# Transformer layer: cross-attention, self-attention and top-2 routed expert feed-forward

A Trainium2 kernel in raw Bass, and a series of changes to it. Each change is traced through the code, then its result is given.

The kernel keeps eight tiles of 128 tokens in `res` and pipelines them over a Python loop in `r`, in which each engine has its own instruction stream. The sync and Activation queues load context, masks and weights, the Tensor engine fills PSUM banks in the order of `FILLS`, and the Activation and Vector engines empty them. Each mask tile in `mask_sb` becomes `bound`, which `softmax` combines with the scores; `attended`, `first_norm` and `second_norm` then carry the tile through both attentions. The GpSimd queue adds the bias, sends routing entries to `slots_m`, gathers the token rows they name for each expert window and scatters the results into `acc`. Explicit semaphores order all of this: a fill is counted on `filled` and its copy on `copied`, and most other buffers have a semaphore of their own.

## The inputs

The reference program's inputs, by name, type and shape:

~~~text
x: float32 [16, 64, 512]
ctx_1024: float32 [16, 1601, 512]
mask_BxSxS2_ik1: int32 [16, 64, 1601]
L0_xattn_gamma: float32 [512]
L0_xattn_beta: float32 [512]
L0_attn_W_qkv: float32 [1536, 512]
L0_attn_W_out: float32 [512, 512]
L0_ffn_router_w: float32 [8, 512]
L0_ffn_expert_w1: float32 [8, 2048, 512]
L0_ffn_expert_w2: float32 [8, 512, 2048]
~~~

## The kernel

This version passes the check below. Parts that the changes do not touch are left out, as marked.

~~~python
from contextlib import ExitStack
import concourse.bass as bass
from concourse import mybir
ALU = mybir.AluOpType
ACT = mybir.ActivationFunctionType
AX = mybir.AxisListType
F32 = mybir.dt.float32
F32R = mybir.dt.float32r
I32 = mybir.dt.int32
P = 128
BATCH, SEQ, D = 16, 64, 512
T = 1601
TILES = BATCH * SEQ // P
KC = D // P
BLK = 512
CHUNKS = -(-T // P)
T_REST = T - (CHUNKS - 1) * P
NBLK = -(-T // BLK)
EXPERTS, FFN = 8, 2048
FB = FFN // BLK
FC = FFN // P
WB, WBLK = 2 * FB, KC * BLK
TOP_K = 2
TOKENS = TILES * P
SLOTS = (TOP_K * TOKENS + EXPERTS * (P - 1)) // P
ROOM = TOKENS // P + 1
PLACES = EXPERTS * ROOM
ROW = 16
WIDTHS = (288, 320, 288, 272, 256, 248, 240, 240)
MORE = 15
WIDEST = max(WIDTHS)
KINDS = WIDTHS + (P,)
LAG = 2
RING = 4
COUNT_AT = (5, 9, 13)
UP_BANKS = 3
TURN = 7
SCALE = float(D) ** -0.5
EPS = 1e-5
MASKED = -9000000000000000.0
LIMIT = 2.0 ** 53
HUGE = 3.0e38
GUESS = float(0x5F3759DF - 2 ** 31)
ROOT_SCALE = (1024.0 / 27.0) ** 2
C_ID, C_TRI, C_ONE, C_ME, C_SPARE, C_EXP = 0, P, 2 * P, 3 * P, 3 * P + 1, 3 * P + 2
C_ROOM = C_EXP + EXPERTS
C_SLOT = C_ROOM + EXPERTS
C_END = C_SLOT + SLOTS * EXPERTS
LOADED_TURNED = 3
PV_ORDER = [NBLK - 1] + list(range(NBLK - 1))
BANKS = 4
RESTS = 2
LAST = TILES - 1
# ... lines 54 to 81 left out
FILLS = list(fill_order())
FILL = {key: i for i, key in enumerate(FILLS)}
def by_act(kind, t, n):
    if kind == "pt":
        return t == LAST - 1
    return n % 2 == 0 if kind in ("wq", "wk", "m") else kind not in ("vo", "out", "qr", "logit", "rank")
ACTS = [by_act(kind, t, n) for kind, t, n in FILLS]
def filled_at(kind, t, n=0):
    return FILL[kind, t, n] + 1
def copied_at(kind, t, n=0):
    i = FILL[kind, t, n]
    return ACTS[i], ACTS[:i + 1].count(ACTS[i])
def bank_at(kind, t, n=0):
    if kind == "wk":
        return n
    return NBLK + FILL[kind, t, n] % BANKS
def bank_before(kind, t, n=0):
    i = FILL[kind, t, n]
    return copied_at(*FILLS[i - BANKS]) if i >= BANKS else None
def scored_at(j, blk):
    return j * (NBLK - 1) + blk + 1
def summed_at(j, blk):
    return j * NBLK + PV_ORDER.index(blk) + 1
class Steps:
    def __init__(self, engine, semaphore):
        self.engine, self.semaphore, self.before, self.n = engine, semaphore, 0, 0
    def then_next(self, instruction):
        instruction.then_inc(self.semaphore, 1)
        self.n += 1
        self.engine.wait_ge(self.semaphore, self.before + self.n)
    def enter(self, turn, per_turn):
        self.start = self.before + self.n
        self.before, self.n, self.per_turn = turn * per_turn + self.start, 0, per_turn
    def leave(self, turns):
        assert self.n == self.per_turn, self.n
        self.before, self.n = self.start + turns * self.per_turn, 0
def tiles_in(width):
    return [(a, min(P, width - a)) for a in range(0, width, P)]
PER_CHUNK = [FC] * len(KINDS)
PER_BLOCK = [WB] * len(KINDS)
PER_WINDOW = [1] * len(KINDS)
PER_TILE = [len(tiles_in(width)) for width in KINDS]
PER_X = [KC] + PER_TILE[1:]
PER_THIRD = [[int(len(tiles_in(width)) > t) for width in KINDS] for t in range(3)]
PER_TURNED = [2 * int(width > 2 * P) for width in KINDS]
PER_TURNED_TILE = [len(tiles_in(width)) * int(width > 2 * P) for width in KINDS]
class Window:
    def __init__(self, kind, turn=None):
        self.kind, self.turn, self.width = kind, turn, KINDS[kind]
        self.tiles = tiles_in(self.width)
        self.turned = self.width > 2 * P
        self.par, self.ring = kind % 2, kind % 4
    def at(self, per_window, k=0):
        base = sum(per_window[:self.kind]) + k
        return base if self.turn is None else self.turn * per_window[self.kind] + base
STATIC = [Window(kind) for kind in range(EXPERTS)]
# ... lines 138 to 143 left out
def yb_of(w, t):
    return (w.at(PER_TILE, t)) % 2 if w.turn is None else 0
def adds_before(w, half):
    if w.turn is None:
        return (w.at(PER_TILE) + 1 - half) // 2
    return STATIC_ADDS[half] + (w.turn if half == 0 else 0)
STATIC_ADDS = [(sum(PER_TILE[:EXPERTS]) + 1 - half) // 2 for half in range(2)]
def y_bank(w, t):
    return UP_BANKS + 2 * w.par + t
def y_free(w):
    same = [v for v in STATIC[:w.kind] if not v.turned and (w.turned or v.par == w.par)]
    return same[-1].at(PER_TILE, len(same[-1].tiles)) if same else 0
def build(nc, x, ctx_in, ctx_turned, mask, gamma, beta, w_qkv, w_out, w_router, w1, w2, consts, acc):
    tokens_x = nc.dram_tensor("tokens_x", (TOKENS + P, D), F32, kind="Internal").ap()
    slots_m = nc.dram_tensor("slots_m", (PLACES * P, ROW), F32, kind="Internal").ap()
    with ExitStack() as stack:
        def sb(name, shape, dt=F32):
            return stack.enter_context(nc.sbuf_tensor(name, shape, dt))
        def sem(name):
            return stack.enter_context(nc.semaphore(name))
        res = sb("res", [P, TILES * D])
        cst = sb("cst", [P, C_END])
        small = sb("small", [P, 64])
# ... lines 167 to 170 left out
        with nc.sbuf_tensor("arena", [P, 45704], F32) as arena:
            pass
        with (nc.sbuf_tensor("before_raw", [P, 13312], F32), nc.sbuf_tensor("w_raw_a", [P, 6, WBLK], F32) as w_raw_a,
              nc.sbuf_tensor("w_raw_b", [P, 2, WBLK], F32) as w_raw_b):
            pass
        with (nc.sbuf_tensor("before_values", [P, 2048], F32), nc.sbuf_tensor("values_high", [P, KC, D], F32R) as values_high):
            pass
        with (nc.sbuf_tensor("before_low0", [P, 7680], F32), nc.sbuf_tensor("values_low0", [P, D], F32R) as values_low0):
            pass
        with (nc.sbuf_tensor("before_low1", [P, 40576], F32), nc.sbuf_tensor("values_low1", [P, D], F32R) as values_low1):
            pass
        with (nc.sbuf_tensor("before_low2", [P, 44680], F32), nc.sbuf_tensor("values_low2", [P, 2, D], F32R) as values_low2):
            pass
        high_c = sb("high_c", [P, 2, WBLK], F32R)
        h_ring = sb("h_ring", [P, RING, 2, WIDEST], F32R)
        yT = sb("yT", [P, KC, WIDEST])
        sb("gap", [P, 256])
        high_a = sb("high_a", [P, 2, WBLK], F32R)
        yb_space = sb("yb_space", [P, 2 * D])
        low_a = sb("low_a", [P, 6, WBLK], F32R)
        low_b = sb("low_b", [P, 2, WBLK], F32R)
        high_b = sb("high_b", [P, 4, WBLK], F32R)
        rows_space = sb("rows_space", [P, 3, D])
        sb("rows_end", [P, 128])
# ... lines 195 to 222 left out
        xrT = view(7168, KC, P)
        raw_v, raw_out = [view(4096 + i * WBLK, KC, D) for i in range(2)]
        pr, prT = own_space[:, 0:P], own_space[:, P:2 * P]
        rw_sb = own_space[:, 2 * P:].rearrange("p (k e) -> p k e", k=KC)
        mask_sb = arena[:, 8192:8192 + T].bitcast(I32)
        bound = arena[:, 9793:9793 + T]
        prob = arena[:, 11394:11394 + T]
        prob_by_row = prob[:, 0:T - T_REST].rearrange("q (b p c) -> q b c p", p=P, c=BLK // P)
        ctxb = [view(13312 + i * 4096, 2, 4, D) for i in range(NBLK - 1)]
        ctxT = [view(25600 + i * 4096, 2, KC, BLK) for i in range(NBLK - 1)]
        ctxb_last = [view(25600 + i * 4096, 2, 4, D) for i in range(NBLK - 1)]
        raw_q, raw_k = [view(17408 + i * WBLK, KC, D) for i in range(2)]
        turned_q, turned_k = [view(21504 + i * WBLK, KC, D) for i in range(2)]
        turned_v = turned_q
        probT = view(37888, CHUNKS, P)
# ... lines 238 to 263 left out
        def rt(*dims):
            n = dims[0] * (dims[1] if len(dims) == 2 else 1)
            a = route[:, at[0]:at[0] + n]
            at[0] += n
            return a.rearrange("p (a b) -> p a b", a=dims[0]) if len(dims) == 2 else a
# ... lines 269 to 287 left out
        past, weighed = rt(MORE, EXPERTS), rt(MORE, EXPERTS)
        taken, more_f = rt(MORE), rt(MORE)
        used = rt(1).bitcast(I32)
        hot_place = [rt(1) for _ in range(2)]
        more_e, more_at = rt(MORE).bitcast(I32), rt(MORE).bitcast(I32)
        assert at[0] <= 1120
        ps = stack.enter_context(nc.psum_tensor("ps", [P, 8 * BLK], F32))
        def bank(i, n=1):
            return ps[:, i * BLK:(i + n) * BLK]
        x_in, x1_in, x2_in, x_rest_in = sem("x_in"), sem("x1_in"), sem("x2_in"), sem("x_rest_in")
        id_in, cst_in, gb_in = sem("id_in"), sem("cst_in"), sem("gb_in")
        wq_in, wk_in = [[sem(f"{name}_in{k}") for k in range(KC)] for name in ("wq", "wk")]
        vo_high, xn_high, xn_split = sem("vo_high"), sem("xn_high"), sem("xn_split")
        wv_in, wo_in, rw_in = sem("wv_in"), sem("wo_in"), sem("rw_in")
        ctx_here = [sem(f"ctx_here{b}") for b in range(NBLK - 1)]
        ctx_last_here = [sem(f"ctx_last_here{b}") for b in range(NBLK - 1)]
        ctxT_here = [sem(f"ctxT_here{b}") for b in range(NBLK - 1)]
        rest_here = [sem(f"rest_here{i}") for i in range(RESTS)]
        mask_in = sem("mask_in")
        v_own, p_own = sem("v_own"), sem("p_own")
        xq_ready = sem("xq_ready")
        filled = sem("filled")
        copied = {True: sem("copied_by_act"), False: sem("copied_by_dve")}
        scored = sem("scored")
        bound_ready = sem("bound_ready")
        masked = sem("masked")
        negtop_ready = sem("negtop_ready")
# ... lines 315 to 337 left out
        raw_here = [sem(f"raw_here{j}") for j in range(WB)]
        w_high_ready, w_ready = sem("w_high_ready"), sem("w_ready")
        x_turned, x_high_ready, x_ready = sem("x_turned"), sem("x_high_ready"), sem("x_ready")
        up_done, gelu_done = sem("up_done"), sem("gelu_done")
        h_high_ready, h_ready = sem("h_high_ready"), sem("h_ready")
        down_done, first_tile_done = sem("down_done"), sem("first_tile_done")
        yT_by_act, yT_by_dve = sem("yT_by_act"), sem("yT_by_dve")
        y_turned, y_ready = sem("y_turned"), sem("y_ready")
        added = [sem(f"added{half}") for half in range(2)]
        block = stack.enter_context(nc.Block())
        def in_use(eng):
            return eng.value_load(used[0:1, :], min_val=0, max_val=MORE)
        def load_block(eng, e, j):
            w, n = (w2, j // 2) if j % 2 else (w1, j // 2)
            eng.dma_start(w_raw[j], w[bass.ds(e, 1), :, n * WBLK:(n + 1) * WBLK].rearrange("o p n -> p (o n)")
                          ).then_inc(raw_here[j], 16)
        def wait_past(eng, semaphore, value):
            if not isinstance(value, int) or value > 0:
                eng.wait_ge(semaphore, value)
        def tile_of(j):
            return res[:, j * D:(j + 1) * D]
        def runs(j):
            return 0 <= j < TILES
        def carry_waits(dve):
            dve.memset(small[:, 20:21], 0.0)
        def carry_pool_waits(pool, own, column=22):
            if not isinstance(own.before, int) or own.before + own.n >= 1:
                pool.wait_ge(own.semaphore, own.before + own.n)
            pool.tensor_tensor(small[:, column:column + 1], small[:, 21:22], small[:, 21:22], ALU.add
                               ).then_inc(own.semaphore, 1)
            own.n += 1
        def wait_copied(eng, kind, t, n=0):
            act, count = copied_at(kind, t, n)
            eng.wait_ge(copied[act], count)
        @block.sync
        def _(sp):
            def load_ctx(p, blk):
                if p == LAST:
                    sp.wait_ge(scored, scored_at(LAST, blk))
                elif p >= 1:
                    sp.wait_ge(pv_block, summed_at(p - 1, blk))
                for b in range(2):
                    sp.dma_start((ctxb_last if p == LAST else ctxb)[blk][:, b, :, :],
                                 ctx_in[2 * p + b, blk * BLK:(blk + 1) * BLK, :].rearrange("(p c) d -> p c d", p=P)
                                 ).then_inc((ctx_last_here if p == LAST else ctx_here)[blk], 16)
            def load_rest(p):
                for b in range(2):
                    sp.dma_start(rest[p % RESTS][0:T_REST, b, :], ctx_in[2 * p + b, (CHUNKS - 1) * P:T, :]
                                 ).then_inc(rest_here[p % RESTS], 16)
            def load_turned(p, blk):
                if p >= 1:
                    sp.wait_ge(scored, scored_at(p - 1, blk))
                for b in range(2):
                    sp.dma_start(ctxT[blk][:, b, :, :], ctx_turned[2 * p + b, :, LOADED_TURNED - 1 - blk, :, :]
                                 ).then_inc(ctxT_here[blk], 16)
            def load_mask(p):
                if p >= 1:
                    sp.wait_ge(bound_ready, p)
                sp.dma_start(mask_sb, mask[p * P:(p + 1) * P, :]).then_inc(mask_in, 16)
            def store_sum(t):
                act, count = copied_at("out", t)
                sp.wait_ge(copied[act], count)
                sp.dma_start(acc[t * P:(t + 1) * P, :], tile_of(t)).then_inc(acc_set, 16)
            def store_token(t):
                sp.wait_ge(xn2_ready, t + 1)
                sp.dma_start(tokens_x[t * P:(t + 1) * P, :], xr[t % 2]).then_inc(x_out[t % 2], 16)
            for raw, first, here in ((raw_q, 0, wq_in), (raw_k, KC, wk_in)):
                for k in range(KC):
                    sp.dma_start(raw[:, k, :], w_qkv[:, (first + k) * D:(first + k + 1) * D]).then_inc(here[k], 16)
            sp.dma_start(res[:, 0:D], x[0:P, :]).then_inc(x_in, 16)
            load_rest(0)
            load_mask(0)
            for blk in range(NBLK - 1):
                load_turned(0, blk)
            sp.dma_start(raw_v, w_qkv[:, 2 * WBLK:].rearrange("p (k h) -> p k h", k=KC)).then_inc(wv_in, 16)
            sp.dma_start(raw_out, w_out.rearrange("p (k h) -> p k h", k=KC)).then_inc(wo_in, 16)
            load_rest(1)
            sp.wait_ge(table_set, 1)
            sp.dma_start(slots_m.rearrange("(p s) d -> p s d", p=P), nobody).then_inc(zero_out, 16)
            load_mask(1)
            for blk in range(NBLK - 1):
                load_turned(1, blk)
            load_ctx(0, 0)
            sp.dma_start(res[:, 2 * D:3 * D], x[2 * P:3 * P, :]).then_inc(x2_in, 16)
            load_mask(2)
            sp.wait_ge(filled, filled_at("vo", 0, KC - 1))
            load_ctx(0, 1)
            load_ctx(0, 2)
            for r in range(1, TILES):
                if runs(r + 1):
                    for blk in range(NBLK - 1):
                        load_turned(r + 1, blk)
                if r == 1:
                    sp.dma_start(res[:, 3 * D:].rearrange("p (t d) -> p t d", d=D),
                                 x[3 * P:, :].rearrange("(t p) d -> p t d", p=P)).then_inc(x_rest_in, 16)
                for blk in range(NBLK - 1):
                    load_ctx(r, blk)
                    if blk == 0 and runs(r + 2):
                        load_mask(r + 2)
                if r == LAST:
                    for blk in range(NBLK - 1):
                        sp.wait_ge(pv_block, summed_at(LAST - 1, blk))
                        load_block(sp, 0, 2 * blk)
                        load_block(sp, 0, 2 * blk + 1)
                if runs(r - 2):
                    store_token(r - 2)
            sp.wait_ge(pv_block, summed_at(LAST, 0))
# ... lines 445 to 470 left out
            with sp.If(more > 0):
                with sp.Fori(0, MORE) as i:
                    with sp.If(more > i):
                        w = Window(EXPERTS, i)
                        e = sp.value_load(more_e[0:1, bass.ds(i, 1)], min_val=0, max_val=EXPERTS - 1)
                        sp.wait_ge(up_done, w.at(PER_CHUNK))
                        sp.wait_ge(down_done, w.at(PER_CHUNK))
                        for j in range(WB):
                            load_block(sp, e, j)
        @block.gpsimd
        def _(pool):
            own = Steps(pool, p_own)
            def bounds(p):
                pool.wait_ge(mask_in, p * 16 + 16)
                if p >= 1:
                    wait_copied(pool, "qr", p - 1)
                carry_pool_waits(pool, own)
                pool.tensor_scalar(bound, mask_sb, 0, MASKED - LIMIT, ALU.is_equal, ALU.mult).then_inc(bound_ready, 1)
            def add_bias(j):
                pool.wait_ge(xq_ready, j + 1)
                carry_pool_waits(pool, own)
                pool.tensor_tensor(tile_of(j), tile_of(j), bet, ALU.add).then_inc(biased, 1)
            def places_kept(t):
                pool.wait_ge(sent, t * (16 * TOP_K))
                if t < LAST:
                    pool.tensor_tensor(small[:, 40 + t:41 + t], small[:, 21:22], small[:, 21:22], ALU.add
                                       ).then_inc(places_free, 1)
            def send(t):
                par = t % 2
                if 1 <= t < LAST:
                    places_kept(t)
                pool.wait_ge(gates_ready, t + 1)
                pool.wait_ge(pos_ready, t + 1)
                carry_pool_waits(pool, own)
                for n in range(TOP_K):
                    where = bass.IndirectOffsetOnAxis(ap=pos[par][:, n:n + 1], axis=0)
                    pool.indirect_dma_start(out=slots_m, out_offset=where, in_=meta[par][:, n, :], in_offset=None
                                            ).then_inc(sent, 16)
            pool.iota(row_no, pattern=[[1, PLACES]], base=0, channel_multiplier=PLACES).then_inc(row_counted, 1)
            own.then_next(pool.memset(small[:, 21:22], 0.0))
            for n in range(2):
                pool.memset(small[:, 24 + n:25 + n], 0.0).then_inc(places_free, 1)
            bounds(0)
            pool.wait_ge(gb_in, 32)
            add_bias(0)
            bounds(1)
            pool.wait_ge(zero_out, 16)
            for r in range(1, TILES):
                add_bias(r)
                if runs(r + 1):
                    bounds(r + 1)
                if runs(r - 3):
                    send(r - 3)
            rows = Steps(pool, row_steps)
            def table(w, row, ring, here):
                n = len(w.tiles)
                pool.dma_start(ahead[ring][:, 0:n, :], slots_m[bass.ds(row, n * P), :].rearrange("(t p) d -> p t d", p=P)
                               ).then_inc(here, 16)
            def gather(w, ring):
                for t, (a, m) in enumerate(w.tiles):
                    carry_pool_waits(pool, rows, 27)
                    pool.indirect_dma_start(
                        out=xg[t][0:m, :], out_offset=None, in_=tokens_x,
                        in_offset=bass.IndirectOffsetOnAxis(ap=ahead[ring][:, t, :].bitcast(I32)[0:m, 1:2], axis=0)
                    ).then_inc(x_here[t], 16)
            def fetch(w, row):
                table(w, row, w.ring, m_here)
                pool.wait_ge(x_turned, w.at(PER_X))
                pool.wait_ge(m_here, w.at(PER_WINDOW, 1) * 16)
                gather(w, w.ring)
# ... lines 541 to 555 left out
            def add(w):
                for half in range(2):
                    wait_past(pool, added[half], adds_before(w, half) * 16)
                for t, (a, m) in enumerate(w.tiles):
                    pool.wait_ge(y_ready, w.at(PER_TILE, t + 1))
                    carry_pool_waits(pool, own)
                    pool.indirect_dma_start(
                        out=acc, out_offset=bass.IndirectOffsetOnAxis(ap=ahead[w.ring][:, t, :].bitcast(I32)[0:m, 1:2],
# ... lines 564 to 590 left out
            for half in range(2):
                pool.wait_ge(added[half], STATIC_ADDS[half] * 16)
        @block.tensor
        def _(pe):
            att_ps = bank(NBLK - 1)
            def open_fill(kind, t, n=0):
                if (prev := bank_before(kind, t, n)) is not None:
                    act, count = prev
                    pe.wait_ge(copied[act], count)
                return bank(bank_at(kind, t, n))
# ... lines 601 to 627 left out
            def turn_query(p):
                pe.wait_ge(xq_ready, p + 1)
                turn_rows("xq", p, xq)
# ... lines 631 to 649 left out
            def rest_scores(p):
                wait_copied(pe, "rest1", p)
                o = open_fill("qr", p)
                for k in range(KC):
                    for b in range(2):
# ... lines 655 to 657 left out
            def turn_prob(j):
                pe.wait_ge(exp_done, j + 1)
                for n, blk in enumerate(PV_ORDER):
                    o = open_fill("p", j, n)
                    for c in range(4 * blk, min(4 * blk + 4, CHUNKS)):
                        m = P if c < CHUNKS - 1 else T_REST
                        rows = prob_by_row[:, blk, c % 4, :] if blk < NBLK - 1 else prob[:, c * P:T]
                        mm = pe.transpose(o[0:m, (c % 4) * P:(c % 4 + 1) * P], rows, ident)
                    mm.then_inc(filled, 1)
            def sums(j, blk):
# ... lines 668 to 675 left out
                else:
                    pe.wait_ge(rest_here[j % RESTS], j // RESTS * 32 + 32)
                chunks = range(4 * blk, min(4 * blk + 4, CHUNKS))
                for c in chunks:
                    m = P if c < CHUNKS - 1 else T_REST
# ... lines 681 to 687 left out
            def turn_first(t):
                pe.wait_ge(xn_ready, t + 1)
                turn_rows("xn", t, xn)
# ... lines 691 to 716 left out
            def turn_own_probs(t):
                wait_copied(pe, "s", t)
                o = open_fill("pt", t)
                pe.transpose(o[:, 0:P], pr, ident).then_inc(filled, 1)
            def weigh(t):
                wait_copied(pe, "pt", t)
                wait_copied(pe, "u", t)
                o = open_fill("out", t)
                pe.matmul(o, prT, uu, start=True, stop=True).then_inc(filled, 1)
            def turn_second(t):
                pe.wait_ge(xn2_ready, t + 1)
                turn_rows("xr", t, xr[t % 2])
# ... lines 729 to 736 left out
            def ranks(t):
                par = t % 2
                pe.wait_ge(picked, t + 1)
                o = open_fill("rank", t)[:, 0:EXPERTS]
                pe.matmul(o, ones, cum[t], start=True, stop=False)
                pe.matmul(o, before_me, both[par], start=False, stop=True).then_inc(filled, 1)
            def first_rows():
                pe.wait_ge(masked, 2 * TILES)
# ... lines 745 to 758 left out
            def keep_busy(n, o):
                for _ in range(n):
                    pe.transpose(o[:, 0:P], ident, ident)
# ... lines 762 to 769 left out
            scores(0, 1)
            pe.wait_ge(wv_in, 16)
            for hc in range(KC):
                turn_weights("wv", raw_v, hc)
# ... lines 774 to 847 left out
            for kind, t, n in FILLS[-BANKS:]:
                wait_copied(pe, kind, t, n)
            pe.matmul(bank(6)[:, 0:EXPERTS], ones, cum[TILES], start=True, stop=True).then_inc(count_done, 1)
            keep_busy(6, bank(TURN))
            def turn_x(w, t):
# ... lines 853 to 941 left out
            with pe.If(more > 0):
                with pe.Fori(0, MORE) as i:
                    with pe.If(more > i):
# ... lines 945 to 950 left out
                        for c in range(FC - LAG, FC):
                            down(w, c)
        @block.scalar
        def _(act):
            def copy_fill(kind, t, dst, n=0, shown=None):
                act.wait_ge(filled, filled_at(kind, t, n))
                o = bank(bank_at(kind, t, n))
                act.copy(dst, shown(o) if shown else o).then_inc(copied[True], 1)
            def by_chunk(o):
                return o.rearrange("p (k t) -> p k t", k=KC)
            def copy_query(p):
                act.wait_ge(filled, filled_at("xq", p))
                act.mul(xqT, by_chunk(bank(bank_at("xq", p))), SCALE).then_inc(copied[True], 1)
            def copy_rest(p):
                for b in range(2):
                    copy_fill(f"rest{b}", p, ctxT_rest[:, b, :, :], shown=lambda o: by_chunk(o)[:, :, 0:T_REST])
# ... lines 967 to 972 left out
            def load_rest(p):
                act.wait_ge(pv_block, summed_at(p - RESTS, NBLK - 1))
                for b in range(2):
                    act.dma_start(rest[p % RESTS][0:T_REST, b, :], ctx_in[2 * p + b, (CHUNKS - 1) * P:T, :]
                                  ).then_inc(rest_here[p % RESTS], 16)
            def exps(j):
                act.wait_ge(negtop_ready, j + 1)
                nc.scalar.activation(prob, prob, ACT.Exp, bias=negtop[:, j % 2:j % 2 + 1], scale=1.0,
                                     accum_out=rowsum[:, j % 2:j % 2 + 1]).then_inc(exp_done, 1)
            def own_exps(t):
# ... lines 983 to 988 left out
                for b in range(2):
                    q = slice(64 * b, 64 * b + 64)
                    e = nc.scalar.activation(pr[q, 64 * b:64 * b + 64], o[q, 64 * b:64 * b + 64], ACT.Exp,
                                             bias=own_negtop[q, :], scale=SCALE, accum_out=own_sum[q, :])
                e.then_inc(copied[True], 1)
            def high_xn(t):
                wait_copied(act, "xn", t)
# ... lines 996 to 998 left out
            def gate_exp(t):
                act.wait_ge(ratio_set, t + 1)
                nc.scalar.activation(ratio[t % 2], ratio[t % 2], ACT.Exp).then_inc(ratio_ready, 1)
            def split_high(w, j):
                act.wait_ge(raw_here[j], w.at([1] * len(KINDS), 1) * 16)
                act.copy(w_high[j], w_raw[j]).then_inc(w_high_ready, 1)
# ... lines 1005 to 1010 left out
            act.dma_start(cst[:, C_TRI:], consts[:, C_TRI:]).then_inc(cst_in, 16)
            act.dma_start(res[:, D:2 * D], x[P:2 * P, :]).then_inc(x1_in, 16)
            act.dma_start(gam, gamma.partition_broadcast(P)).then_inc(gb_in, 16)
            act.dma_start(bet, beta.partition_broadcast(P)).then_inc(gb_in, 16)
            act.dma_start(rw_sb, w_router.rearrange("p (k e) -> p k e", k=KC)).then_inc(rw_in, 16)
            for n in range(0, KC, 2):
# ... lines 1017 to 1028 left out
            for r in range(1, TILES):
                copy_probs(r - 1)
                if runs(r - 2):
                    copy_fill("xn", r - 2, xnT, shown=by_chunk)
                    high_xn(r - 2)
                if runs(r - 3):
                    gate_exp(r - 3)
                exps(r)
                if runs(r - 2):
                    copy_fill("g", r - 2, gT, shown=by_chunk)
                if runs(r - 2):
                    own_exps(r - 2)
                    copy_fill("u", r - 2, uu)
                if runs(r + 1):
                    load_rest(r + 1)
                if runs(r + 1):
                    copy_query(r + 1)
                    copy_rest(r + 1)
                if runs(r - 2):
                    copy_fill("xr", r - 2, xrT, shown=by_chunk)
            copy_probs(LAST)
# ... lines 1050 to 1071 left out
            def gelu(w, c):
                act.wait_ge(up_done, w.at(PER_CHUNK, c + 1))
                wait_past(act, h_ready, w.at(PER_CHUNK, c - 1))
                nc.scalar.activation(hid[:, c % 2, 0:w.width], bank(c % UP_BANKS)[:, 0:w.width], ACT.Gelu).then_inc(gelu_done, 1)
            def high_h(w, c):
                act.wait_ge(gelu_done, w.at(PER_CHUNK, c + 1))
                wait_past(act, down_done, w.at(PER_CHUNK, c - RING + 1))
                act.copy(h_ring[:, c % RING, 0, 0:w.width], hid[:, c % 2, 0:w.width]).then_inc(h_high_ready, 1)
# ... lines 1080 to 1111 left out
            with act.If(more > 0):
                with act.Fori(0, MORE) as i:
                    with act.If(more > i):
# ... lines 1115 to 1118 left out
                        for c in range(FC):
                            gelu(w, c)
                            high_h(w, c)
        @block.vector
        def _(dve):
            own = Steps(dve, v_own)
            def rsqrt(variance):
                own.then_next(dve.tensor_scalar(var, variance, EPS, ROOT_SCALE, ALU.add, ALU.mult))
                own.then_next(dve.tensor_scalar(rstd.bitcast(I32), var.bitcast(I32), -0.5, GUESS, ALU.mult, ALU.add))
                own.then_next(dve.scalar_tensor_tensor(out=half, in0=rstd, scalar=rstd, in1=var,
                                                       op0=ALU.mult, op1=ALU.mult))
                own.then_next(dve.scalar_tensor_tensor(out=half, in0=half, scalar=-10.0 / 3.0, in1=half,
                                                       op0=ALU.add, op1=ALU.mult))
                own.then_next(dve.scalar_tensor_tensor(out=rstd, in0=half, scalar=5.0, in1=rstd,
                                                       op0=ALU.add, op1=ALU.mult))
                own.then_next(dve.scalar_tensor_tensor(out=half, in0=rstd, scalar=rstd, in1=var,
                                                       op0=ALU.mult, op1=ALU.mult))
                own.then_next(dve.scalar_tensor_tensor(out=rstd, in0=half, scalar=-64.0 / 3.0, in1=rstd,
                                                       op0=ALU.add, op1=ALU.mult))
# ... lines 1138 to 1141 left out
                own.then_next(dve.bn_aggr(mv, stats))
            def normalize(dst, src):
                moments(src)
                rsqrt(mv[:, 1:2])
                return dve.tensor_scalar(dst, src, mv[:, 0:1], rstd, ALU.subtract, ALU.mult)
            def copy_fill(kind, n, dst):
                dve.wait_ge(filled, filled_at(kind, 0, n))
                dve.tensor_copy(dst, bank(bank_at(kind, 0, n))).then_inc(copied[False], 1)
            def queries(p):
                dve.wait_ge((x_in, x1_in, x2_in, x_rest_in)[min(p, 3)], 16)
                if p >= 1:
                    dve.wait_ge(filled, filled_at("xq", p - 1))
                normalize(xq, tile_of(p)).then_inc(xq_ready, 1)
            def softmax(j):
                dve.wait_ge(bound_ready, j + 1)
                if j >= 1:
                    dve.wait_ge(filled, filled_at("p", j - 1, NBLK - 1))
                for a, b, blk in ((0, 2 * BLK, 1), (2 * BLK, 3 * BLK, 2)):
                    dve.wait_ge(scored, scored_at(j, blk))
                    dve.scalar_tensor_tensor(out=prob[:, a:b], in0=bound[:, a:b], scalar=LIMIT, in1=ps[:, a:b],
                                             op0=ALU.add, op1=ALU.min).then_inc(masked, 1)
                dve.wait_ge(filled, filled_at("qr", j))
                dve.scalar_tensor_tensor(out=prob[:, 3 * BLK:T], in0=bound[:, 3 * BLK:T], scalar=LIMIT,
                                         in1=bank(bank_at("qr", j))[:, 0:T_REST], op0=ALU.add, op1=ALU.min
                                         ).then_inc(copied[False], 1)
                dve.wait_ge(masked, j * 2 + 2)
                wait_copied(dve, "qr", j)
                own.then_next(dve.tensor_reduce(top, prob, AX.X, ALU.max))
                dve.tensor_scalar(negtop[:, j % 2:j % 2 + 1], top, -1.0, None, ALU.mult).then_inc(negtop_ready, 1)
            def attended(j):
                dve.wait_ge(exp_done, j + 1)
                own.then_next(dve.reciprocal(inv, rowsum[:, j % 2:j % 2 + 1]))
                dve.wait_ge(pv_block, j * NBLK + NBLK)
                moments(bank(NBLK - 1))
                own.then_next(dve.tensor_scalar(var, mv[:, 1:2], inv, inv, ALU.mult, ALU.mult))
                rsqrt(var)
                own.then_next(dve.tensor_tensor(rstd, rstd, inv, ALU.mult))
                if j == 0:
                    dve.wait_ge(filled, filled_at("vo", 0, KC - 1))
                else:
                    dve.wait_ge(filled, filled_at("xn", j - 1))
                dve.scalar_tensor_tensor(out=att, in0=bank(NBLK - 1), scalar=mv[:, 0:1], in1=gam,
                                         op0=ALU.subtract, op1=ALU.mult).then_inc(att_read, 1)
                dve.wait_ge(att_read, j + 1)
                dve.wait_ge(biased, j + 1)
                dve.scalar_tensor_tensor(out=tile_of(j), in0=att, scalar=rstd, in1=tile_of(j),
                                         op0=ALU.mult, op1=ALU.add).then_inc(res1, 1)
            def first_norm(t):
# ... lines 1190 to 1192 left out
                if t >= 1:
                    dve.wait_ge(filled, filled_at("xn", t - 1))
                normalize(xn, tile_of(t)).then_inc(xn_ready, 1)
            def tops(t):
                dve.wait_ge(filled, filled_at("s", t))
                o = bank(bank_at("s", t))
                for b in range(2):
                    q = slice(64 * b, 64 * b + 64)
                    own.then_next(dve.tensor_reduce(own_top[q, :], o[q, 64 * b:64 * b + 64], AX.X, ALU.max))
                dve.tensor_scalar(own_negtop, own_top, -SCALE, None, ALU.mult).then_inc(top_ready, 1)
            def own_sums(t):
                wait_copied(dve, "s", t)
                own.then_next(dve.reciprocal(own_inv, own_sum))
            def copy_pt(t):
                own_sums(t)
                dve.wait_ge(filled, filled_at("pt", t))
                dve.tensor_copy(prT, bank(bank_at("pt", t))[:, 0:P]).then_inc(copied[False], 1)
            def low_xn(t):
                dve.wait_ge(xn_high, t + 1)
                dve.tensor_tensor(xn_parts[:, 1, :, :], xnT, xn_parts[:, 0, :, :].bitcast(F32), ALU.subtract
                                  ).then_inc(xn_split, 1)
            def second_norm(t):
                dve.wait_ge(filled, filled_at("out", t))
                dve.scalar_tensor_tensor(out=tile_of(t), in0=bank(bank_at("out", t)), scalar=own_inv,
                                         in1=tile_of(t), op0=ALU.mult, op1=ALU.add).then_inc(copied[False], 1)
                wait_copied(dve, "out", t)
                if t >= 2:
                    dve.wait_ge(filled, filled_at("xr", t - 2))
                    dve.wait_ge(x_out[t % 2], t // 2 * 16)
                normalize(xr[t % 2], tile_of(t)).then_inc(xn2_ready, 1)
            def route_first(t):
                par = t % 2
# ... lines 1225 to 1228 left out
                for n in range(TOP_K):
# ... lines 1230 to 1232 left out
                    own.then_next(dve.scalar_tensor_tensor(out=tmp, in0=src, scalar=best[:, n:n + 1], in1=expert_key,
                                                           op0=ALU.is_equal, op1=ALU.mult))
                    own.then_next(dve.tensor_reduce(low, tmp, AX.X, ALU.min))
                    own.then_next(dve.tensor_scalar(pick[par][n], tmp, low, None, ALU.is_equal))
                    if n == 0:
                        own.then_next(dve.scalar_tensor_tensor(out=logit2, in0=pick[par][0], scalar=-HUGE, in1=logit,
# ... lines 1239 to 1260 left out
            def hot_places(t):
                par = t % 2
                dve.wait_ge(filled, filled_at("rank", t))
                own.then_next(dve.scalar_tensor_tensor(out=hot_place[par], in0=bank(bank_at("rank", t))[:, 0:1], scalar=1.0,
                                                       in1=both[par][:, 0:1], op0=ALU.add, op1=ALU.mult))
                dve.tensor_scalar(hot[par], place_no, hot_place[par], None, ALU.is_equal).then_inc(hot_ready, 1)
            def split_low(w, j):
                dve.wait_ge(w_high_ready, w.at(PER_BLOCK, j + 1))
                dve.tensor_tensor(w_low[j], w_raw[j], w_high[j].bitcast(F32), ALU.subtract).then_inc(w_ready, 1)
# ... lines 1270 to 1281 left out
            queries(0)
            for n in range(1, KC, 2):
                copy_fill("m", n, scores_w[:, n, :])
            dve.wait_ge(cst_in, 16)
            own.then_next(dve.tensor_copy(token, me))
            own.then_next(dve.tensor_scalar(room_row, room_at, float(ROOM * P) / TOKENS, None, ALU.mult))
            for p in range(EXPERTS):
                own.then_next(dve.memset(capacity[:, p:p + 1], float(WIDTHS[p])))
            queries(1)
            softmax(0)
            for n in range(KC):
                dve.wait_ge(vo_high, n + 1)
                dve.tensor_tensor(values_low[n], bank(bank_at("vo", 0, n)), values_high[:, n, :].bitcast(F32), ALU.subtract
                                  ).then_inc(copied[False], 1)
            for r in range(1, TILES):
                if runs(r - 3):
                    route_first(r - 3)
                softmax(r)
                if runs(r - 2):
                    low_xn(r - 2)
                if runs(r - 3):
                    gates(r - 3)
                    route_second(r - 3)
                if runs(r - 2):
                    tops(r - 2)
                if runs(r + 1):
                    queries(r + 1)
                if runs(r - 2):
                    copy_pt(r - 2)
                    second_norm(r - 2)
                attended(r - 1)
                first_norm(r - 1)
            route_first(LAST - 2)
            split_low(STATIC[0], 0)
            low_xn(LAST - 1)
            gates(LAST - 2)
# ... lines 1318 to 1345 left out
            def count_order():
# ... lines 1347 to 1352 left out
                own.then_next(dve.tensor_tensor(pairs, place.unsqueeze(1).to_broadcast(by_pair),
                                                slot_no[:, 0:EXPERTS, :], ALU.is_equal))
                own.then_next(dve.tensor_tensor(pairs2, pairs, expert_key.unsqueeze(1).to_broadcast(by_pair), ALU.mult))
                own.then_next(dve.tensor_reduce(order_f, pairs2, AX.X, ALU.add))
# ... lines 1357 to 1381 left out
            def count_places():
# ... lines 1383 to 1387 left out
                own.then_next(dve.scalar_tensor_tensor(out=more_f, in0=taken, scalar=float(P), in1=more_f,
                                                       op0=ALU.mult, op1=ALU.add))
                dve.tensor_scalar(more_at, more_f, base[:, 0:1], float((PLACES - 1) * P), ALU.add, ALU.min
                                  ).then_inc(more_ready, 1)
            def low_h(w, c):
                dve.wait_ge(h_high_ready, w.at(PER_CHUNK, c + 1))
                dve.tensor_tensor(h_ring[:, c % RING, 1, 0:w.width], hid[:, c % 2, 0:w.width],
                                  h_ring[:, c % RING, 0, 0:w.width].bitcast(F32), ALU.subtract).then_inc(h_ready, 1)
# ... lines 1396 to 1463 left out
def kernel(x, ctx_1024, mask_BxSxS2_ik1, L0_xattn_gamma, L0_xattn_beta, L0_attn_W_qkv, L0_attn_W_out,
# ... lines 1465 to 1477 left out
    a = {
# ... lines 1479 to 1484 left out
        "beta": np.asarray(L0_xattn_beta),
        "w_qkv": np.asarray(L0_attn_W_qkv).reshape(D, 3, KC, P).transpose(3, 1, 2, 0).reshape(P, -1),
        "w_out": np.asarray(L0_attn_W_out).reshape(D, KC, P).transpose(2, 1, 0).reshape(P, -1),
        "w_router": np.asarray(L0_ffn_router_w).reshape(EXPERTS, KC, P).transpose(2, 1, 0).reshape(P, -1),
# ... lines 1489 to 1495 left out
    args = [nc.dram_tensor(k, v.shape, mybir.dt.from_np(v.dtype), kind="ExternalInput").ap() for k, v in a.items()]
    out = nc.dram_tensor("out_0", (TOKENS + P, D), F32, kind="ExternalOutput").ap()
# ... lines 1498 to 1501 left out
~~~

## The check

Each version is built for the chip and then run in the instruction-level simulator with its race detector on. The run must end, and the outputs must be finite and agree with the reference within bounds. A version can fail by a data race (a PSUM bank conflict among them), a semaphore race, a deadlock, NaN or inf, wrong values, a read of memory that it has not written, or a refusal by the build. The simulator fills memory that was never written with NaN and refuses most reads of bytes that still belong to an earlier tile.

## Change 1, to the kernel above

~~~diff
--- before.py
+++ after.py
@@ -294,7 +294,8 @@
         ps = stack.enter_context(nc.psum_tensor("ps", [P, 8 * BLK], F32))
         def bank(i, n=1):
             return ps[:, i * BLK:(i + n) * BLK]
-        x_in, x1_in, x2_in, x_rest_in = sem("x_in"), sem("x1_in"), sem("x2_in"), sem("x_rest_in")
+        x_in, x1_in, x2_in = sem("x_in"), sem("x1_in"), sem("x2_in")
+        x_later_in = [sem(f"x_later_in{i}") for i in range(2)]
         id_in, cst_in, gb_in = sem("id_in"), sem("cst_in"), sem("gb_in")
         wq_in, wk_in = [[sem(f"{name}_in{k}") for k in range(KC)] for name in ("wq", "wk")]
         vo_high, xn_high, xn_split = sem("vo_high"), sem("xn_high"), sem("xn_split")
@@ -406,10 +407,11 @@
                     sp.dma_start(raw[:, k, :], w_qkv[:, (first + k) * D:(first + k + 1) * D]).then_inc(here[k], 16)
             sp.dma_start(res[:, 0:D], x[0:P, :]).then_inc(x_in, 16)
             load_rest(0)
+            load_turned(0, 0)
+            load_turned(0, 1)
+            sp.dma_start(raw_v, w_qkv[:, 2 * WBLK:].rearrange("p (k h) -> p k h", k=KC)).then_inc(wv_in, 16)
             load_mask(0)
-            for blk in range(NBLK - 1):
-                load_turned(0, blk)
-            sp.dma_start(raw_v, w_qkv[:, 2 * WBLK:].rearrange("p (k h) -> p k h", k=KC)).then_inc(wv_in, 16)
+            load_turned(0, 2)
             sp.dma_start(raw_out, w_out.rearrange("p (k h) -> p k h", k=KC)).then_inc(wo_in, 16)
             load_rest(1)
             sp.wait_ge(table_set, 1)
@@ -427,9 +429,8 @@
                 if runs(r + 1):
                     for blk in range(NBLK - 1):
                         load_turned(r + 1, blk)
-                if r == 1:
-                    sp.dma_start(res[:, 3 * D:].rearrange("p (t d) -> p t d", d=D),
-                                 x[3 * P:, :].rearrange("(t p) d -> p t d", p=P)).then_inc(x_rest_in, 16)
+                if runs(r + 2):
+                    sp.dma_start(tile_of(r + 2), x[(r + 2) * P:(r + 3) * P, :]).then_inc(x_later_in[r % 2], 16)
                 for blk in range(NBLK - 1):
                     load_ctx(r, blk)
                     if blk == 0 and runs(r + 2):
@@ -480,12 +481,6 @@
         @block.gpsimd
         def _(pool):
             own = Steps(pool, p_own)
-            def bounds(p):
-                pool.wait_ge(mask_in, p * 16 + 16)
-                if p >= 1:
-                    wait_copied(pool, "qr", p - 1)
-                carry_pool_waits(pool, own)
-                pool.tensor_scalar(bound, mask_sb, 0, MASKED - LIMIT, ALU.is_equal, ALU.mult).then_inc(bound_ready, 1)
             def add_bias(j):
                 pool.wait_ge(xq_ready, j + 1)
                 carry_pool_waits(pool, own)
@@ -510,15 +505,11 @@
             own.then_next(pool.memset(small[:, 21:22], 0.0))
             for n in range(2):
                 pool.memset(small[:, 24 + n:25 + n], 0.0).then_inc(places_free, 1)
-            bounds(0)
             pool.wait_ge(gb_in, 32)
             add_bias(0)
-            bounds(1)
             pool.wait_ge(zero_out, 16)
             for r in range(1, TILES):
                 add_bias(r)
-                if runs(r + 1):
-                    bounds(r + 1)
                 if runs(r - 3):
                     send(r - 3)
             rows = Steps(pool, row_steps)
@@ -1148,10 +1139,16 @@
                 dve.wait_ge(filled, filled_at(kind, 0, n))
                 dve.tensor_copy(dst, bank(bank_at(kind, 0, n))).then_inc(copied[False], 1)
             def queries(p):
-                dve.wait_ge((x_in, x1_in, x2_in, x_rest_in)[min(p, 3)], 16)
+                if p < 3:
+                    dve.wait_ge((x_in, x1_in, x2_in)[p], 16)
+                else:
+                    dve.wait_ge(x_later_in[p % 2], (p - 1) // 2 * 16)
                 if p >= 1:
                     dve.wait_ge(filled, filled_at("xq", p - 1))
                 normalize(xq, tile_of(p)).then_inc(xq_ready, 1)
+            def bounds(j):
+                dve.wait_ge(mask_in, j * 16 + 16)
+                dve.tensor_scalar(bound, mask_sb, 0, MASKED - LIMIT, ALU.is_equal, ALU.mult).then_inc(bound_ready, 1)
             def softmax(j):
                 dve.wait_ge(bound_ready, j + 1)
                 if j >= 1:
@@ -1177,6 +1174,7 @@
                 rsqrt(var)
                 own.then_next(dve.tensor_tensor(rstd, rstd, inv, ALU.mult))
                 if j == 0:
+                    dve.wait_ge(gb_in, 32)
                     dve.wait_ge(filled, filled_at("vo", 0, KC - 1))
                 else:
                     dve.wait_ge(filled, filled_at("xn", j - 1))
@@ -1288,7 +1286,9 @@
             for p in range(EXPERTS):
                 own.then_next(dve.memset(capacity[:, p:p + 1], float(WIDTHS[p])))
             queries(1)
+            bounds(0)
             softmax(0)
+            bounds(1)
             for n in range(KC):
                 dve.wait_ge(vo_high, n + 1)
                 dve.tensor_tensor(values_low[n], bank(bank_at("vo", 0, n)), values_high[:, n, :].bitcast(F32), ALU.subtract
@@ -1305,6 +1305,7 @@
                 if runs(r - 2):
                     tops(r - 2)
                 if runs(r + 1):
+                    bounds(r + 1)
                     queries(r + 1)
                 if runs(r - 2):
                     copy_pt(r - 2)
~~~

The change moves `bounds` from the GpSimd queue to the Vector queue, reorders early sync-queue loads, loads later `x` tiles singly on the two `x_later_in` semaphores, and adds a Vector wait on `gb_in`. Two things are to be checked: whether each `x_later_in` threshold in `queries` implies that its own tile has landed, and whether every `load_mask` wait on `bound_ready` can be met without a cycle.

At `r` from 1 to 5 the sync queue loads tile `r + 2` and raises `x_later_in[r % 2]` by 16: tiles 3, 5, 7 on one semaphore, 4, 6 on the other. `queries(p)` asks for `(p - 1) // 2 * 16`, that is 16, 32, 48 and 16, 32. The Trainium skill's page "DMA: Bandwidth & Descriptors" warns that two transfers in flight on one semaphore mix their counts. Here `store_token(r - 2)` closes the sync iteration by waiting for `second_norm(r - 2)`, which follows `queries(r + 1)` on the Vector queue. Tile `r + 3`, next on the semaphore of tile `r + 1`, is issued after it, so each threshold means its own tile.

`load_mask(p)` needs `bounds(p - 1)`, which needs `load_mask(p - 1)`, earlier on the sync queue. Sync waits ahead of `load_mask(r + 2)` name scores of tile `r` and sums of tile `r - 1`; the Vector asks for that mask only in iteration `r + 1`. `softmax(r)` waits on `masked` and `qr`, so its reads of `bound` end before `bounds(r + 1)`. None of these waits points forward, so no circle forms. `attended(0)` reads `gam` behind its own wait for 32 on `gb_in`.

Verdict: it passes the check.

Result: the version passed the check.

## Change 2, on top of change 1

~~~diff
--- before.py
+++ after.py
@@ -481,6 +481,12 @@
         @block.gpsimd
         def _(pool):
             own = Steps(pool, p_own)
+            def bounds(p):
+                pool.wait_ge(mask_in, p * 16 + 16)
+                if p >= 1:
+                    wait_copied(pool, "qr", p - 1)
+                carry_pool_waits(pool, own)
+                pool.tensor_scalar(bound, mask_sb, 0, MASKED - LIMIT, ALU.is_equal, ALU.mult).then_inc(bound_ready, 1)
             def add_bias(j):
                 pool.wait_ge(xq_ready, j + 1)
                 carry_pool_waits(pool, own)
@@ -505,11 +511,15 @@
             own.then_next(pool.memset(small[:, 21:22], 0.0))
             for n in range(2):
                 pool.memset(small[:, 24 + n:25 + n], 0.0).then_inc(places_free, 1)
+            bounds(0)
             pool.wait_ge(gb_in, 32)
             add_bias(0)
+            bounds(1)
             pool.wait_ge(zero_out, 16)
             for r in range(1, TILES):
                 add_bias(r)
+                if runs(r + 1):
+                    bounds(r + 1)
                 if runs(r - 3):
                     send(r - 3)
             rows = Steps(pool, row_steps)
@@ -1146,9 +1156,6 @@
                 if p >= 1:
                     dve.wait_ge(filled, filled_at("xq", p - 1))
                 normalize(xq, tile_of(p)).then_inc(xq_ready, 1)
-            def bounds(j):
-                dve.wait_ge(mask_in, j * 16 + 16)
-                dve.tensor_scalar(bound, mask_sb, 0, MASKED - LIMIT, ALU.is_equal, ALU.mult).then_inc(bound_ready, 1)
             def softmax(j):
                 dve.wait_ge(bound_ready, j + 1)
                 if j >= 1:
@@ -1286,9 +1293,7 @@
             for p in range(EXPERTS):
                 own.then_next(dve.memset(capacity[:, p:p + 1], float(WIDTHS[p])))
             queries(1)
-            bounds(0)
             softmax(0)
-            bounds(1)
             for n in range(KC):
                 dve.wait_ge(vo_high, n + 1)
                 dve.tensor_tensor(values_low[n], bank(bank_at("vo", 0, n)), values_high[:, n, :].bitcast(F32), ALU.subtract
@@ -1305,7 +1310,6 @@
                 if runs(r - 2):
                     tops(r - 2)
                 if runs(r + 1):
-                    bounds(r + 1)
                     queries(r + 1)
                 if runs(r - 2):
                     copy_pt(r - 2)
~~~

The change returns `bounds` and its calls to the GpSimd queue, and keeps the reordered loads, the `x_later_in` semaphores and the Vector wait on `gb_in`. Two things are to be checked: whether `bounds(p)` overwrites `bound` only after `softmax(p - 1)` has finished reading it, and whether `load_mask` refills `mask_sb` only after the GpSimd read that `bound_ready` counts.

On the GpSimd queue `bounds(p)` runs `wait_copied(pool, "qr", p - 1)` for every `p` from 1. `by_act` leaves `qr` to the Vector engine, so the count is on `copied[False]`. `softmax(p - 1)` reads `bound` in three pieces, columns 0 to 1024, 1024 to 1536 and 1536 to 1601, and the third instruction raises that semaphore. The Vector queue is a strict FIFO, so the other two reads lie ahead of it. `softmax(p)` in turn waits for `bound_ready` of `p + 1`. The write for tile `p` therefore falls between the two groups of readers.

`bounds(0)`, `bounds(1)` and the six calls at `r` from 1 to 6 raise `bound_ready` eight times, once per tile. A GpSimd instruction completes only when all eight cores have finished reading and writing. `load_mask(p)` waits for `p`, so `bounds(p - 1)` is done with `mask_sb`. That leaves one mask transfer in flight, and `mask_in` reaches `p * 16 + 16` only with its data. `bounds(r + 1)` needs `queries(r)` and `softmax(r)`, and neither of those needs it.

Verdict: it passes the check.

Result: the version passed the check.

## Change 3, on top of change 2

~~~diff
--- before.py
+++ after.py
@@ -1181,7 +1181,6 @@
                 rsqrt(var)
                 own.then_next(dve.tensor_tensor(rstd, rstd, inv, ALU.mult))
                 if j == 0:
-                    dve.wait_ge(gb_in, 32)
                     dve.wait_ge(filled, filled_at("vo", 0, KC - 1))
                 else:
                     dve.wait_ge(filled, filled_at("xn", j - 1))
~~~

The change deletes the Vector queue's wait on `gb_in` in `attended(0)`, while `bounds` stays on the GpSimd queue. Two things are to be checked: whether the GpSimd wait on `gb_in` precedes the `bounds(1)` whose `bound_ready` increment `softmax(1)` awaits, and whether `softmax(1)` precedes the read of `gam` in `attended(0)` on the Vector queue.

The Activation queue loads `gam` and `bet`, each raising `gb_in` by 16, so 32 is reached only when both have landed. On the GpSimd queue the printed order is `bounds(0)`, `pool.wait_ge(gb_in, 32)`, `add_bias(0)`, `bounds(1)`. The queue cannot pass the wait earlier, so the second increment of `bound_ready` comes after `gam` is complete. `bounds(0)`, ahead of the wait, supplies only the first increment.

The Vector loop at `r = 1` calls `softmax(1)`, which opens with `dve.wait_ge(bound_ready, j + 1)`, a threshold of 2. Only `bounds(1)` brings the count to 2. `attended(r - 1)`, here `attended(0)`, is called near the end of the same iteration and holds the first printed read of `gam`. The order is thus: both loads, the GpSimd wait, `bounds(1)`, the Vector wait in `softmax(1)`, the read. Later calls of `attended` follow on the same queue. In the printed lines `bet` is read only by `add_bias`, behind the GpSimd wait. Taking a wait away adds no new circle, so every read stays ordered and the queues run on.

Verdict: it passes the check.

Result: the version passed the check.

## Change 4, on top of change 1

~~~diff
--- before.py
+++ after.py
@@ -345,7 +345,7 @@
         yT_by_act, yT_by_dve = sem("yT_by_act"), sem("yT_by_dve")
         y_turned, y_ready = sem("y_turned"), sem("y_ready")
         added = [sem(f"added{half}") for half in range(2)]
-        block = stack.enter_context(nc.Block())
+        block = stack.enter_context(nc.Block(no_gpsimd_drain=True))
         def in_use(eng):
             return eng.value_load(used[0:1, :], min_val=0, max_val=MORE)
         def load_block(eng, e, j):
@@ -1174,7 +1174,6 @@
                 rsqrt(var)
                 own.then_next(dve.tensor_tensor(rstd, rstd, inv, ALU.mult))
                 if j == 0:
-                    dve.wait_ge(gb_in, 32)
                     dve.wait_ge(filled, filled_at("vo", 0, KC - 1))
                 else:
                     dve.wait_ge(filled, filled_at("xn", j - 1))
~~~

The change builds the block with `no_gpsimd_drain=True` and deletes the Vector wait on `gb_in` in `attended(0)`, with `bounds` on the Vector queue. Two things are to be checked: whether the GpSimd queue's own waits cover all its transfers before the block ends, and whether some remaining wait orders the load of `gam` before its read in `attended(0)`.

The GpSimd stream closes with `pool.wait_ge(added[half], STATIC_ADDS[half] * 16)`: 20 static tiles, 10 per half, 160 on each semaphore. Its static scatters are awaited there, so the missing drain is likely not what decides.

`act.dma_start(gam, ...)` raises `gb_in`, and with the Vector wait gone the only printed wait on it is `pool.wait_ge(gb_in, 32)` ahead of `add_bias(0)`. `bounds` runs on the Vector queue here, so `bound_ready` is the Vector's own count and brings nothing from GpSimd. Up to the first instruction of `attended(0)` that reads `gam`, the printed Vector waits are on loads of `x`, `mask_in`, `cst_in`, `scored`, `filled`, `vo_high`, `exp_done`, `pv_block` and counts that the Vector raises itself. None of them lies behind `gb_in`.

`biased`, which does, is awaited only after that instruction, for the next one. The Activation queue issued the load long before `exps`, but the Trainium skill's page "DMA: Bandwidth & Descriptors" lets only the full semaphore count stand for landed data. The read of `gam` is unordered against its load, which is a data race.

Verdict: it fails with a data race.

Result: the version failed with a data race.

~~~text
RaceCondition: Single-core race (core 0)
READ(arena) without proper synchronization with prior op WRITE(arena) that updates gb_in to 16, but this READ only waited on gb_in >= 0. The prior op is SDMA packets on HWDGE queue of Activation (qActDynamicHW) engines 0,1,2,3,4,5,6,7,8,9,10,11,12,13,14,15 (#3 on engine 0).
Prior Instruction I-6450 : ACT DMACopy out=[dt.float32@arena_set+41088:[[45704, 128], [1, 512]]] in=[dt.float32@in_gamma_set:[[0, 128], [1, 512]]] queue=qActDynamicHW mode=Copy oob_is_err=True cce_op=AluOpType.bypass single_packet=False ant_dge_precooked=True  update:S[gb_in]+=16
[cut]
~~~

## Change 5, on top of change 2

~~~diff
--- before.py
+++ after.py
@@ -345,7 +345,7 @@
         yT_by_act, yT_by_dve = sem("yT_by_act"), sem("yT_by_dve")
         y_turned, y_ready = sem("y_turned"), sem("y_ready")
         added = [sem(f"added{half}") for half in range(2)]
-        block = stack.enter_context(nc.Block())
+        block = stack.enter_context(nc.Block(no_gpsimd_drain=True))
         def in_use(eng):
             return eng.value_load(used[0:1, :], min_val=0, max_val=MORE)
         def load_block(eng, e, j):
@@ -511,15 +511,11 @@
             own.then_next(pool.memset(small[:, 21:22], 0.0))
             for n in range(2):
                 pool.memset(small[:, 24 + n:25 + n], 0.0).then_inc(places_free, 1)
-            bounds(0)
             pool.wait_ge(gb_in, 32)
             add_bias(0)
-            bounds(1)
             pool.wait_ge(zero_out, 16)
             for r in range(1, TILES):
                 add_bias(r)
-                if runs(r + 1):
-                    bounds(r + 1)
                 if runs(r - 3):
                     send(r - 3)
             rows = Steps(pool, row_steps)
@@ -1156,6 +1152,9 @@
                 if p >= 1:
                     dve.wait_ge(filled, filled_at("xq", p - 1))
                 normalize(xq, tile_of(p)).then_inc(xq_ready, 1)
+            def bounds(j):
+                dve.wait_ge(mask_in, j * 16 + 16)
+                dve.tensor_scalar(bound, mask_sb, 0, MASKED - LIMIT, ALU.is_equal, ALU.mult).then_inc(bound_ready, 1)
             def softmax(j):
                 dve.wait_ge(bound_ready, j + 1)
                 if j >= 1:
@@ -1293,7 +1292,9 @@
             for p in range(EXPERTS):
                 own.then_next(dve.memset(capacity[:, p:p + 1], float(WIDTHS[p])))
             queries(1)
+            bounds(0)
             softmax(0)
+            bounds(1)
             for n in range(KC):
                 dve.wait_ge(vo_high, n + 1)
                 dve.tensor_tensor(values_low[n], bank(bank_at("vo", 0, n)), values_high[:, n, :].bitcast(F32), ALU.subtract
@@ -1310,6 +1311,7 @@
                 if runs(r - 2):
                     tops(r - 2)
                 if runs(r + 1):
+                    bounds(r + 1)
                     queries(r + 1)
                 if runs(r - 2):
                     copy_pt(r - 2)
~~~

The change moves the `bounds` calls to the Vector queue, leaves the GpSimd definition uncalled, keeps the Vector wait on `gb_in`, and builds the block with `no_gpsimd_drain=True`. Two things are to be checked: whether each Vector `bounds` call precedes the `softmax` needing its `bound_ready` increment without a cycle through `load_mask`, and whether the GpSimd queue's own waits cover its transfers at block end.

The Vector order is `queries(1)`, `bounds(0)`, `softmax(0)`, `bounds(1)`, and then `bounds(r + 1)` after `softmax(r)` for `r` from 1 to 6. That is eight increments of `bound_ready`, each ahead of the `softmax` that needs it; the uncalled GpSimd definition adds none. `softmax(r)` waits on `masked` and on `qr`, so all three reads of `bound` are over before the next write. `load_mask(p)` needs `bounds(p - 1)`, which needs `load_mask(p - 1)`, down to `load_mask(0)`, which waits for nothing. Ahead of `load_mask(r + 2)` the sync queue waits for scores of tile `r` and sums of tile `r - 1`, while the Vector wants that mask only at `r + 1`. The chain never returns on itself. `attended(0)` has its own wait for 32 on `gb_in`.

The GpSimd stream scatters 20 static tiles and closes by waiting for 160 on each `added` semaphore, ten transfers per half. `sent` and `m_here` are awaited in `places_kept` and `fetch`. An extra window's last scatter has no printed wait, but the end of its loop is among the lines left out, so the absent drain likely uncovers none.

Verdict: it passes the check.

Result: the version passed the check.

## Change 6, on top of change 2

~~~diff
--- before.py
+++ after.py
@@ -345,7 +345,7 @@
         yT_by_act, yT_by_dve = sem("yT_by_act"), sem("yT_by_dve")
         y_turned, y_ready = sem("y_turned"), sem("y_ready")
         added = [sem(f"added{half}") for half in range(2)]
-        block = stack.enter_context(nc.Block())
+        block = stack.enter_context(nc.Block(no_gpsimd_drain=True))
         def in_use(eng):
             return eng.value_load(used[0:1, :], min_val=0, max_val=MORE)
         def load_block(eng, e, j):
@@ -1156,6 +1156,9 @@
                 if p >= 1:
                     dve.wait_ge(filled, filled_at("xq", p - 1))
                 normalize(xq, tile_of(p)).then_inc(xq_ready, 1)
+            def bounds(j):
+                dve.wait_ge(mask_in, j * 16 + 16)
+                dve.tensor_scalar(bound, mask_sb, 0, MASKED - LIMIT, ALU.is_equal, ALU.mult).then_inc(bound_ready, 1)
             def softmax(j):
                 dve.wait_ge(bound_ready, j + 1)
                 if j >= 1:
@@ -1293,7 +1296,9 @@
             for p in range(EXPERTS):
                 own.then_next(dve.memset(capacity[:, p:p + 1], float(WIDTHS[p])))
             queries(1)
+            bounds(0)
             softmax(0)
+            bounds(1)
             for n in range(KC):
                 dve.wait_ge(vo_high, n + 1)
                 dve.tensor_tensor(values_low[n], bank(bank_at("vo", 0, n)), values_high[:, n, :].bitcast(F32), ALU.subtract
~~~

The change adds a Vector `bounds` with calls for tiles 0 and 1, keeps all GpSimd `bounds` calls, and builds the block with `no_gpsimd_drain=True`. Two things are to be checked: whether the writes of `bound` by the two engines are ordered against each other and against its readers, and whether each `bound_ready` threshold in `softmax` and `load_mask` still stands for the tile it names.

Both engines now run a `bounds(0)` that reads `mask_sb` and writes `bound`. The Vector one waits only on `mask_in`; the GpSimd one waits on `mask_in` and on its own steps. Neither waits for the other, so the two writes of `bound` are unordered, which is one fault. It belongs to a Vector instruction that must read its input before it writes, and the input is already broken.

`load_mask(1)` waits for `bound_ready` of 1, meant to say that tile 0's mask has been consumed. Two instructions now raise that count for tile 0. The GpSimd queue reaches its `bounds(0)` after an `iota` and a few small memsets; the Vector comes to its own only after `queries(0)`, the `m` copies, eight memsets and `queries(1)`. The GpSimd increment alone satisfies the sync queue, which refills `mask_sb` with tile 1.

The Vector `bounds(0)` asks for `0 * 16 + 16` on `mask_in`, which tile 0's load has met. Nothing orders its read of `mask_sb` against the refill: a data race, and on a chip tile 1's mask could serve tile 0.

Verdict: it fails with a data race.

Result: the version failed with a data race.

~~~text
RaceCondition: Single-core race (core 0)
READ(arena) without proper synchronization with prior op WRITE(arena) that updates mask_in to 32, but this READ only waited on mask_in >= 16. The prior op is SDMA packets on HWDGE queue of SP (qSPDynamicHW) engines 0,1,2,3,4,5,6,7,8,9,10,11,12,13,14,15 (#23 on engine 0).
Prior Instruction I-77 :  SP DMACopy wait:S[bound_ready]>=1 out=[dt.int32@arena_set+8192:[[45704, 128], [1, 1601]]] in=[dt.int32@in_mask_set+204928:[[1601, 128], [1, 1601]]] queue=qSPDynamicHW mode=Copy oob_is_err=True cce_op=AluOpType.bypass single_packet=False ant_dge_precooked=True  update:S[mask_in]+=16
[cut]
~~~
